# A change to a kernel

A Trainium2 kernel in raw Bass. Each change is traced through the code before it is run; then its result is given, and at the end why.

## The inputs

From the reference program:

~~~python
kernel_name = 'mk_decoder_preln_d2_seqx_r4_5f9f77'
~~~

The reference program's inputs, by name, type and shape:

~~~text
x: float32 [8, 112, 512]
ctx_2048: float32 [8, 375, 512]
mask_BxS2_ik0: int32 [8, 375]
mask_BxS2_bk0: bool [8, 375]
L0_attn_wq: float32 [512, 512]
L0_attn_bq: float32 [512]
L0_attn_wk: float32 [512, 512]
L0_attn_bk: float32 [512]
L0_attn_wv: float32 [512, 512]
L0_attn_bv: float32 [512]
L0_attn_wo: float32 [512, 512]
L0_attn_bo: float32 [512]
L0_xattn_Wq: float32 [512, 512]
L0_xattn_bq: float32 [512]
L0_xattn_Wk: float32 [512, 512]
L0_xattn_bk: float32 [512]
L0_xattn_Wv: float32 [512, 512]
L0_xattn_bv: float32 [512]
L0_xattn_Wo: float32 [512, 512]
L0_xattn_bo: float32 [512]
L0_xattn_ln_gamma: float32 [512]
L0_xattn_ln_beta: float32 [512]
L0_xattn_residual_scale: float32 []
L0_ffn_ln1_w: float32 [512]
L0_ffn_ln2_w: float32 [512]
L0_ffn_Wq: float32 [512, 4096]
L0_ffn_Wk: float32 [512, 512]
L0_ffn_Wv: float32 [512, 512]
L0_ffn_Wo: float32 [4096, 512]
L0_ffn_Wr: float32 [512, 32]
L0_ffn_expert_bias: float32 [32]
L0_ffn_Wg: float32 [32, 512, 256]
L0_ffn_Wu: float32 [32, 512, 256]
L0_ffn_Wd: float32 [32, 256, 512]
L0_ffn_Wsg: float32 [512, 256]
L0_ffn_Wsu: float32 [512, 256]
L0_ffn_Wsd: float32 [256, 512]
L1_attn_Wq: float32 [512, 512]
L1_attn_Wk: float32 [512, 512]
L1_attn_Wv: float32 [512, 512]
L1_attn_Wo: float32 [512, 512]
L1_attn_learnable_bias: float32 [32, 256]
L1_attn_softmax_offset: float32 [32]
L1_xattn_norm_w: float32 [512]
L1_xattn_wq: float32 [512, 512]
L1_xattn_wk: float32 [512, 512]
L1_xattn_wv: float32 [512, 512]
L1_xattn_wo: float32 [512, 512]
L1_xattn_wg: float32 [512, 512]
L1_ffn_w_gate: float32 [2048, 512]
L1_ffn_w_up: float32 [2048, 512]
L1_ffn_w_down: float32 [512, 2048]
~~~

## The kernel

This version passes the check below. Parts that the changes do not touch are left out, as marked.

~~~python
import math
from collections import namedtuple
from contextlib import ExitStack, contextmanager
import numpy as np
import concourse.bass as bass
from concourse import mybir
F32 = mybir.dt.float32
F32R = mybir.dt.float32r
BF16 = mybir.dt.bfloat16
I32 = mybir.dt.int32
U8 = mybir.dt.uint8
ALU = mybir.AluOpType
# ... lines 13 to 15 left out
B, S, D = 8, 112, 512
# ... lines 17 to 27 left out
E_MOE, TOPK, EI = 32, 8, 256
NC = EI // P
# ... lines 30 to 38 left out
RING = 5
# ... lines 40 to 47 left out
EW = 2 * KC * EI + NC * D
# ... lines 49 to 51 left out
PW = EW // NP_
# ... lines 53 to 117 left out
class Norm:
# ... lines 119 to 148 left out
    def roots(self, pool, b):
# ... lines 150 to 153 left out
        if self.kind == "ln_rms":
            pool.wait_ge(self.rstd_done, b + 1)
            pool.tensor_tensor(ssq, rstd, rstd, ALU.mult).then_inc(self.ssq_done, 1)
            pool.wait_ge(self.ssq_done, 2 * b + 1)
            pool.tensor_tensor(ssq, ssq, self.mv[:, b, 1:2], ALU.mult).then_inc(self.ssq_done, 1)
# ... lines 159 to 162 left out
    def rows(self, dve, b):
        dve.wait_ge(self.rstd_done, b + 1)
        dve.tensor_scalar(self.h[:, b, :], self.src[:, b, :], self.mv[:, b, 0:1], self.rstd[:, b:b + 1],
                          ALU.subtract, ALU.mult).then_inc(self.h_done, 1)
        if self.kind == "ln_rms":
            dve.wait_ge(self.rrms_done, b + 1)
            dve.wait_ge(self.h_done, b + 1)
            dve.scalar_tensor_tensor(self.y[:, b, :], self.h[:, b, :], self.rrms[:, b:b + 1], self.w,
                                     ALU.mult, ALU.mult).then_inc(self.y_done, 1)
# ... lines 172 to 197 left out
    def vector(self, dve):
# ... lines 199 to 226 left out
        for b in range(NT):
            dve.tensor_scalar(h[:, b, :], src[:, b, :], mv[:, b, 0:1], rstd[:, b:b + 1],
                              ALU.subtract, ALU.mult).then_inc(self.h_done, 1)
# ... lines 230 to 274 left out
def project(nc, g, norm, name, w_dram, M, out, weights, bias=None, scale=None, rope=None, value=None, also=None,
            early=None, meanwhile=None, parts=None, spill=None, needs=None,
            halve=None, attend=None):
    with ExitStack() as ctx:
        def sb(n, shape, dt=F32):
            return ctx.enter_context(nc.sbuf_tensor(f"{name}_{n}", shape, dt))
# ... lines 281 to 399 left out
        def _(pool):
# ... lines 401 to 412 left out
            def body(i, last):
# ... lines 414 to 417 left out
                for u in range(2):
                    if not last:
                        split_low(i + 1, u)
                    for t in range(NH if rope else 0):
                        r = 2 * u + t
                        pool.wait_ge(swap_done, 8 * i + 2 * r + 2)
                        pool.tensor_tensor(tokens(turned[:, r, :]), tokens(turned[:, r, :]), table(rope[1]),
                                           ALU.mult).then_inc(sin_done, 1)
# ... lines 426 to 437 left out
        def _(dve):
# ... lines 439 to 442 left out
            def body(i, last):
                for u in range(2):
                    for t in range(NH):
# ... lines 446 to 450 left out
                        if rope:
# ... lines 452 to 455 left out
                            dve.tensor_tensor(tokens(cosd[:, r, :]), tokens(bank_of(i, r)[:, 0:HT]), table(rope[0]),
                                              ALU.mult).then_inc(cos_done, 1)
                        elif bias is not None:
                            dve.tensor_scalar(dst, bank_of(i, r)[:, 0:HT], bias[:, 2 * i + u:2 * i + u + 1], scale or 1.0,
                                              ALU.add, ALU.mult).then_inc(out_done, 1)
                        else:
                            dve.tensor_scalar(dst, bank_of(i, r)[:, 0:HT], scale or 1.0, None,
                                              ALU.mult).then_inc(out_done, 1)
# ... lines 464 to 523 left out
def self_attention(nc, g, block, sem, v_lo_done, out_done, all_out, halves_done, name, low, x, qT, kT, v, v_parts, heads, scale,
                   bias, wo_dram, tables_dram, v_bias=None, wo_bias=None, sink=None, bias_in=None, halves=None, q_even=None,
                   following=None):
    SG = heads // 16
# ... lines 528 to 533 left out
    def sb(n, shape, dt=F32):
        made = nc.alloc_sbuf_tensor_at(f"{name}_{n}", shape, dt, offset=at[0])
        at[0] = (at[0] + 4 * math.prod(shape[1:]) + 31) // 32 * 32
        return made
# ... lines 538 to 640 left out
    def _(dve):
        def scale_bias_max(n, j):
# ... lines 643 to 645 left out
            dve.scalar_tensor_tensor(s_rows[:, n % 2, j, :, 0:S],
                                     ps_s[j][0:S, 0:4 * S].rearrange("p (h s) -> p h s", h=4), scale,
                                     bias(n % SG, j), ALU.mult, ALU.add).then_inc(sr_done, 1)
# ... lines 649 to 655 left out
        def heads_out(b):
# ... lines 657 to 660 left out
            for to, at in ring_parts(b):
                o = dve.tensor_tensor(oT[:, :, to], by_head(ps_o[:, 0:KC * S])[:, :, at], r_T[:, :, at], ALU.mult)
# ... lines 663 to 702 left out
        for n in range(N):
# ... lines 704 to 706 left out
            ends = n % SG == SG - 1
            if ends:
                few_inverses(b)
            for j in range(4):
                if n + 2 < N:
                    scale_bias_max(n + 2, j)
                if ends and j == 0:
                    heads_out(b)
            if ends and b:
# ... lines 716 to 816 left out
def cross_attention(nc, g, name, x, qT, ctx_dram, context, w_hi, w_lo, wo_dram, kind, k_bias=None, v_bias=None,
# ... lines 818 to 821 left out
    with ExitStack() as ctx:
        def sb(n, shape, dt=F32):
            return ctx.enter_context(nc.sbuf_tensor(f"{name}_{n}", shape, dt))
# ... lines 825 to 858 left out
        assert nc.sbuf_base <= (ROWS_AT if clip else GATE_AT - 4 * EW), (name, nc.sbuf_base, ROWS_AT if clip else GATE_AT - 4 * EW)
# ... lines 860 to 947 left out
        def _(dve):
            def keys_values(b, m):
# ... lines 950 to 963 left out
                else:
                    dve.tensor_scalar(v[:, b % 2, c, :], ps_kv[n % 2][0:CW, :], mask_cols[:, b * CK + c:b * CK + c + 1],
                                      None, ALU.mult).then_inc(kv_done, 1)
# ... lines 967 to 995 left out
            def heads_out(b):
# ... lines 997 to 1006 left out
                for to, at in ring_parts(b):
                    o = dve.tensor_tensor(oT[:, :, to], by_head(ps_o[:, 0:KC * S])[:, :, at], r_T[:, :, at], ALU.mult)
                o.then_inc(oT_done, 1)
            def rows_of(b):
                dve.wait_ge(y_done, b + 1)
                if clip:
                    dve.scalar_tensor_tensor(y_rows[:, :], ps_y[:, :], norm.rs, norm.bo_rs,
                                             ALU.mult, ALU.add).then_inc(rows_done, 1)
                else:
                    dve.tensor_tensor(y_rows[:, :], ps_y[:, :], gate[:, b, :], ALU.mult).then_inc(rows_done, 1)
            def add(b):
                dve.wait_ge(rows_done, b + 1)
                if clip:
# ... lines 1020 to 1024 left out
                    dve.scalar_tensor_tensor(scaled[:, :], y_rows[:, :], mv[:, 0:1], norm.gamma,
                                             ALU.subtract, ALU.mult).then_inc(sc_done, 1)
                else:
                    dve.tensor_tensor(x[:, b, :], x[:, b, :], y_rows[:, :], ALU.add).then_inc(add_done, 1)
            def finish(b):
                if clip:
# ... lines 1031 to 1033 left out
                    dve.scalar_tensor_tensor(x[:, b, :], scaled[:, :], rstd[:, 0:1], x[:, b, :], ALU.mult, ALU.add
# ... lines 1035 to 1289 left out
def group_attention(nc, g, name, x2, q, kT, v_parts, weights, wq_dram, wo_dram, rope, causal, refill):
# ... lines 1291 to 1297 left out
    with ExitStack() as ctx:
        def sb(n, shape, dt=F32):
            return ctx.enter_context(nc.sbuf_tensor(f"{name}_{n}", shape, dt))
# ... lines 1301 to 1390 left out
        def _(pool):
# ... lines 1392 to 1397 left out
            def sine(i):
# ... lines 1399 to 1401 left out
                pool.tensor_tensor(tokens(turned[:, i % 2, :]), tokens(turned[:, i % 2, :]), table(rope[1]),
                                   ALU.mult).then_inc(sin_done, 1)
# ... lines 1404 to 1407 left out
            def probabilities(n, u):
                pool.wait_ge(r_done, 2 * n + u + 1)
                pool.tensor_tensor(p_at(n, u), p_at(n, u), r_den[:, deep(n), u, :].unsqueeze(2).broadcast_to([S, 4, S]),
                                   ALU.mult).then_inc(pn_done, 1)
# ... lines 1412 to 1494 left out
        def _(dve):
            def cosine(i):
# ... lines 1497 to 1502 left out
                dve.tensor_tensor(tokens(q[:, m, t * HT:(t + 1) * HT]), tokens(ps_q[i % 2][:, 0:HT]), table(rope[0]),
                                  ALU.mult).then_inc(cos_done, 1)
# ... lines 1505 to 1517 left out
            def scale_mask_max(n, u):
# ... lines 1519 to 1521 left out
                dve.scalar_tensor_tensor(p_at(n, u), heads(score_bank(n, u)[0:S]), scale, causal, ALU.mult,
# ... lines 1523 to 1640 left out
                    if k == NT - 1 and h % 2 and h < GQ - 1:
                        y.then_inc(wo_free, 1)
                if to_head == GQ:
                    y.then_inc(y_done, 1)
            for i in range(GQ + 1):
                query(i)
            scores(0)
            for i in range(GQ + 1, LEAD):
                query(i)
            for n in range(N):
                if n < DEEP:
                    for u in range(2):
                        turn(n, u)
                query(unit_a(n))
                tiles_now = list(full_at(n))
                if n + 2 >= DEEP:
                    tiles_now = [(grp, k, at, at + GQ // 2) for grp, k, _, _ in tiles_now for at in (0, GQ // 2)]
                    out_rows(*tiles_now.pop(0))
                for m in softmax_in(n):
                    scores(m)
                if n + 1 >= DEEP:
                    values(n)
                for now in tiles_now:
                    out_rows(*now)
                if n + 1 < DEEP:
                    values(n)
                elif n + 1 < N:
                    for u in range(2):
                        turn(n + 1, u)
                query(unit_b(n))
            out_rows(NG - 1, NT - 1, 0, GQ)
def moe(nc, g, name, x, x_back, x2, w, wr_dram, bias, consts_dram, w_dram, rows_dram, sums_dram):
    with ExitStack() as ctx:
        def sb(n, shape, dt=F32):
            return ctx.enter_context(nc.sbuf_tensor(f"{name}_{n}", shape, dt))
        sem = ctx.enter_context(semaphores(nc, name))
        front_at = (nc.sbuf_base + 31) // 32 * 32
        scT = sb("scT", [E_MOE, T])
        score = sb("score", [P, NT, E_MOE])
        biased = sb("biased", [P, NT, E_MOE])
        replaced = sb("replaced", [P, NT, E_MOE])
        part = sb("part", [P, NT, E_MOE])
        key = sb("key", [P, NT, E_MOE])
        sb("spare_words", [P, 32])
        after_scores = (nc.sbuf_base + 31) // 32 * 32
        mc = sb("consts", [P, NMCONST])
        wr = sb("wr", [P, KC, E_MOE])
        largest = sb("largest", [P, NT, TOPK])
        assert NMCONST + KC * E_MOE + NT * TOPK >= HR
        assert 4 * (T + 5 * NT * E_MOE + 32) >= 4 * (2 * KC * P + 2 * D)
        bT = nc.alloc_sbuf_tensor_at(f"{name}_bT", [P, 2, KC, P], F32, offset=front_at)
        yb = nc.alloc_sbuf_tensor_at(f"{name}_yb", [P, 2, D], F32, offset=front_at + 4 * 2 * KC * P)
        y = sb("y", [P, NT, D])
        hT = sb("hT", [P, KC, T])
        shared = sb("shared", [P, EW])
        ring = sb("ring", [P, (RING + 1) * EW])
        mv = sb("mv", [P, NT, 2])
        ms = sb("ms", [P, NT])
        rrms = sb("rrms", [P, NT])
        total = sb("total", [P, NT])
        r_total = sb("r_total", [P, NT])
        chosen = sb("chosen", [P, NT, E_MOE], BF16)
        before = sb("before", [P, P], BF16)
        steps = sb("steps", [E_MOE, 2 * E_MOE], BF16)
        ones = sb("ones16", [P, P], BF16)
        over = sb("over", [E_MOE, T // HP])
        nb = sb("nb", [E_MOE, 1])
        nb16 = sb("nb16", [E_MOE, P], BF16)
        first = sb("first", [P, E_MOE])
        place = sb("place", [P, NT, TOPK])
        blk = sb("blk", [P, NT, TOPK])
        row = sb("row", [P, NT, TOPK])
        ended = sb("ended", [E_MOE, 1])
        past = sb("past", [E_MOE, NHC], BF16)
        etab = sb("etab", [1, NHC], I32)
        used = sb("used", [E_MOE, 1])
        used16 = sb("used16", [E_MOE, 2], BF16)
        rank = sb("rank", [E_MOE, 1])
        ranked = sb("ranked", [E_MOE, E_MOE], BF16)
        id16 = sb("id16", [E_MOE, 2], BF16)
# ... lines 1721 to 1727 stand in the diff
        one_row = sb("one_row", [P, 4, TOPK, P], F32R)
        one_blk = sb("one_blk", [P, 4, TOPK, NBC], F32R)
        assert 4 * TOPK * (P + NBC) >= 2 * EW
        upper = nc.alloc_sbuf_tensor_at(f"{name}_upper", [P, 2, EW], F32, offset=upper_at)
        spare = sb("spare", [P, NBC])
        idx = sb("idx", [P, NBC], I32)
        upper_idx = sb("upper_idx", [HP, NBC], I32)
        rows = [sb(f"slot_rows{i}", [P, HR]) for i in range(NR - 1)]
        rows.append(nc.alloc_sbuf_tensor_at(f"{name}_slot_rows{NR - 1}", [P, HR], F32, offset=after_scores))
        zero = rows[2][:, :]
        silu = sb("silu", [P, 2, EI])
        prod = sb("prod", [P, 2, EI])
        aT = sb("aT", [P, 2, NC, P])
        ps_n, ps_r = g.bank[0:4], g.bank[4:6]
        ps_gu, ps_a, ps_d, ps_t = g.bank[0:2], g.bank[2], g.bank[3:5], g.bank[5:7]
        ps_c, ps_l = g.bank[5], g.bank[7]
        ps_pos = ps_c[:, 0:NT * E_MOE].rearrange("p (b e) -> p b e", b=NT)
        ps_cnt = ps_c[0:E_MOE, 256:258]
        ps_start = ps_c[:, 260:260 + 2 * E_MOE]
        ps_end = ps_c[0:E_MOE, 328:330]
        ps_etab = ps_c[0:E_MOE, 332:332 + NHC]
        ps_rank = ps_c[0:E_MOE, 332 + NHC:334 + NHC]
        ps_rtab = g.bank[6][0:2, 0:NHC]
        ps_order = g.bank[6][0:2, 160:160 + E_MOE]
        ps_ends = g.bank[6][0:2, 192:192 + E_MOE]
        ps_used = g.bank[6][0:2, 224:224 + E_MOE]
        halves = (slice(0, HP), slice(HP, P))
        def mconst(n):
            return mc[:, MCONSTS[n][0]:MCONSTS[n][0] + MCONSTS[n][1]]
        LOADS = (NT + 1) // 2
        (consts_in, wr_in, shared_in, ring_in, rows_set, tail_set, share_set, sums_set) = map(sem, (
            "consts_in", "wr_in", "shared_in", "ring_in", "rows_set", "tail_set", "share_set", "sums_set"))
        early_in = [sem(f"early_in{h}") for h in range(LOADS)]
        late_in = [sem(f"late_in{h}") for h in range(LOADS)]
        rows_in = [sem(f"rows_in{i}") for i in range(NR)]
        summed = [sem(f"summed{i}") for i in range(4)]
        odd_in, odd_first, odd_done = map(sem, ("odd_in", "odd_first", "odd"))
        (zero_set, c16_done, aggr_done, sq_done, ms_done, rrms_done, y_done, tr_done, hT_done, x_done) = map(sem, (
            "zero", "c16", "aggr", "sq", "ms", "rrms", "y", "tr", "hT", "x"))
        (sc_done, scT_done, sct_done, sig_done, step, pos_done, nb_step, start_done, key_step, etab_done,
         or_done, list_done, idx_done) = map(sem, (
             "sc", "scT", "sct", "sig", "step", "pos", "nb_step", "start", "key_step", "etab", "or",
             "list", "idx"))
        (gu_done, silu_done, prod_done, at_done, aT_done, dn_done, add_done) = map(sem, (
            "gu", "silu", "prod", "at", "aT", "dn", "add"))
        (bt_done, bT_done, yb_done, upper_done) = map(sem, ("bt", "bT", "yb", "upper"))
        (tab_step, rank_mm, tab_mm, tabs_done, ob_done, row_done, first_sum, total_sum) = map(sem, (
            "tab_step", "rank_mm", "tab_mm", "tabs", "ob", "row", "first_sum", "total_sum"))
        block = ctx.enter_context(nc.Block())
        STEP_MASK = 2 * NT + 2
        STEP_SHARE = 2 * NT + 6
        def sums_of(n):
            return n % 2 if n < NBLK - TAIL else 0
        def pairs_in(at, n):
            return sum(sums_of(m) == at for m in range(n))
        def load_even(e, i, into, arrived):
            e.wait_ge(summed[i], 16 * pairs_in(0, NBLK))
            for h in range(LOADS):
                to = min(2 * h + 2, NT)
                e.dma_start(into[:, 2 * h:to, :],
                            sums_dram[i][2 * h * P:to * P, :].rearrange("(b s) d -> s b d", s=P)
                            ).then_inc(arrived[h], 16)
        def unit_of(b):
            return b if b < FRONT else NBLK + b
        def added_by(u):
            return min(u + 1, FRONT) + max(u - FRONT - NBLK + 1, 0)
        @block.sync
        def _(sp):
            sp.dma_start(wr[:, :, :], wr_dram).then_inc(wr_in, 16)
            sp.dma_start(mc[:, :], consts_dram).then_inc(consts_in, 16)
            sp.dma_start(shared[:, :], w_dram[E_MOE]).then_inc(shared_in, 16)
            sp.wait_ge(zero_set, 1)
            sp.dma_start(rows_dram[T:TROWS, :], zero).then_inc(tail_set, 16)
            for i in range(4):
                sp.dma_start(sums_dram[i].rearrange("(a p) d -> p a d", p=P),
                             zero[:, 0:D].unsqueeze(1).broadcast_to([P, TROWS // P, D])).then_inc(sums_set, 16)
            for b in range(NT):
                sp.wait_ge(y_done, b + 1)
                sp.dma_start(rows_dram[tile(b), 0:D], y[:, b, :]).then_inc(rows_set, 16)
            sp.wait_ge(step, STEP_SHARE)
            sp.dma_start(rows_dram[0:T, D:HR].rearrange("(b s) e -> s b e", b=NT), score[:, :, :]).then_inc(share_set, 16)
            sp.wait_ge(tabs_done, 4)
            for r in range(E_MOE):
                if r >= RING:
                    last = sp.value_load(ends[0:1, r - RING:r - RING + 1], min_val=0, max_val=NBLK)
                expert = sp.value_load(order[0:1, r:r + 1], min_val=0, max_val=E_MOE - 1)
                at = sp.value_load(slots_at[0:1, r:r + 1], min_val=0, max_val=RING * EW)
                if r:
                    sp.wait_ge(ring_in, 16 * r)
                if r >= RING:
                    sp.wait_ge(dn_done, last + FRONT)
                sp.dma_start(ring[:, bass.ds(at, EW)], w_dram[bass.ds(expert, 1)].squeeze(0)).then_inc(ring_in, 16)
# ... lines 1820 to 1860 left out
        def _(act):
# ... lines 1862 to 1901 left out
            def upper_slot(n):
                rank = act.value_load(rtab[0:1, 2 * n + 1:2 * n + 2], min_val=0, max_val=E_MOE - 1)
                slot = act.snap(rank % RING * EW)
# ... lines 1905 to 1912 left out
            def copy_upper_down(n, slot):
                if n >= 2:
                    act.wait_ge(dn_done, FRONT + n - 1)
                act.activation(upper[:, n % 2, 2 * KC * EI:EW], ring[:, bass.ds(slot + 2 * KC * EI, NC * D)],
# ... lines 1917 to 1923 left out
            act.wait_ge(tabs_done, 4)
# ... lines 1925 to 1952 left out
        def _(dve):
            def prod_shared(b):
                u = unit_of(b)
                dve.wait_ge(silu_done, u + 1)
                if u >= 2:
                    dve.wait_ge(at_done, u - 1)
                dve.tensor_tensor(prod[:, u % 2, :], ps_gu[u % 2][:, EI:2 * EI], silu[:, u % 2, :],
                                  ALU.mult).then_inc(prod_done, 1)
            def add_shared(b):
                u = unit_of(b)
                dve.wait_ge(dn_done, u + 1)
                dve.wait_ge(x_done, b + 1)
                if b >= FRONT:
                    dve.wait_ge(odd_done, b + 1)
                dve.tensor_tensor(x[:, b, :], ps_d[u % 2][:, :], x[:, b, :], ALU.add).then_inc(add_done, 1)
            def rows_of(b):
                if b >= 4:
                    dve.wait_ge(list_done, b - 3)
                dve.tensor_tensor(one_blk[:, b % 4], mconst("count")[:, 0:NBC].unsqueeze(1).broadcast_to([P, TOPK, NBC]),
                                  blk[:, b, :].unsqueeze(2).broadcast_to([P, TOPK, NBC]), ALU.is_equal).then_inc(ob_done, 1)
                dve.tensor_tensor(one_row[:, b % 4], mconst("count")[:, 0:P].unsqueeze(1).broadcast_to([P, TOPK, P]),
                                  row[:, b, :].unsqueeze(2).broadcast_to([P, TOPK, P]), ALU.is_equal).then_inc(row_done, 1)
            def choose():
                dve.wait_ge(sig_done, 1)
                dve.tensor_tensor(biased[:, :, :], score[:, :, :], bias.unsqueeze(1).broadcast_to([P, NT, E_MOE]),
                                  ALU.add).then_inc(step, 1)
                dve.wait_ge(step, 1)
                for b in range(NT):
                    dve.max(largest[:, b, :], biased[:, b, :]).then_inc(step, 1)
                for b in range(NT):
                    dve.wait_ge(step, 2 + b)
                    dve.match_replace(replaced[:, b, :], largest[:, b, :], biased[:, b, :], NEG).then_inc(step, 1)
                dve.wait_ge(step, 1 + 2 * NT)
                dve.tensor_tensor(chosen[:, :, :], biased[:, :, :], replaced[:, :, :], ALU.not_equal).then_inc(step, 1)
                dve.wait_ge(step, STEP_MASK)
                dve.tensor_tensor(part[:, :, :], chosen[:, :, :], score[:, :, :], ALU.mult).then_inc(step, 1)
                dve.wait_ge(step, STEP_MASK + 1)
                dve.tensor_reduce(total[:, :], part[:, :, :], AX_X, ALU.add).then_inc(step, 1)
                dve.wait_ge(step, STEP_MASK + 2)
                dve.reciprocal(r_total[:, :], total[:, :]).then_inc(step, 1)
                dve.wait_ge(step, STEP_MASK + 3)
                dve.tensor_tensor(score[:, :, :], part[:, :, :], r_total[:, :].unsqueeze(2).broadcast_to([P, NT, E_MOE]),
                                  ALU.mult).then_inc(step, 1)
            def count_blocks():
                dve.wait_ge(pos_done, 1)
                dve.tensor_copy(nb[:, :], ps_cnt[:, 0:1]).then_inc(nb_step, 1)
                dve.wait_ge(nb_step, 1)
                dve.tensor_scalar(over[:, :], mconst("halves")[0:E_MOE], nb[:, 0:1], None, ALU.is_lt).then_inc(nb_step, 1)
                dve.wait_ge(nb_step, 2)
                dve.tensor_reduce(nb[:, :], over[:, :], AX_X, ALU.add).then_inc(nb_step, 1)
                dve.wait_ge(nb_step, 3)
                dve.tensor_copy(nb16[:, :], nb[:, :].broadcast_to([E_MOE, P])).then_inc(nb_step, 1)
                dve.tensor_scalar(used[:, :], nb[:, :], 0.5, None, ALU.is_gt).then_inc(tab_step, 1)
                dve.tensor_scalar(used16[:, :], nb[:, :].broadcast_to([E_MOE, 2]), 0.5, None, ALU.is_gt).then_inc(tab_step, 1)
            def places():
                dve.wait_ge(start_done, 1)
                dve.tensor_scalar(first[:, :], ps_start[:, 0:E_MOE], float(HP), 1.0, ALU.mult, ALU.add).then_inc(key_step, 1)
                dve.tensor_copy(ended[:, :], ps_end[:, 0:1]).then_inc(nb_step, 1)
                dve.tensor_copy(ended16[:, :], ps_end[:, 0:2]).then_inc(tab_step, 1)
                dve.tensor_copy(rank[:, :], ps_rank[:, 0:1]).then_inc(tab_step, 1)
                dve.wait_ge(key_step, 1)
                dve.tensor_tensor(key[:, :, :], ps_pos, first[:, :].unsqueeze(1).broadcast_to([P, NT, E_MOE]),
                                  ALU.add).then_inc(key_step, 1)
                dve.wait_ge(nb_step, 5)
                dve.tensor_scalar(past[:, :], mconst("count")[0:E_MOE, 0:NHC], ended[:, 0:1], None,
                                  ALU.is_ge).then_inc(nb_step, 1)
                dve.wait_ge(tab_step, 4)
                dve.tensor_scalar(ranked[:, :], mconst("count")[0:E_MOE, 0:E_MOE], rank[:, 0:1], used[:, 0:1],
                                  ALU.is_equal, ALU.mult).then_inc(tab_step, 1)
                dve.wait_ge(key_step, 2)
                dve.tensor_tensor(key[:, :, :], key[:, :, :], chosen[:, :, :], ALU.mult).then_inc(key_step, 1)
                dve.wait_ge(key_step, 3)
                for b in range(NT):
                    dve.max(place[:, b, :], key[:, b, :]).then_inc(key_step, 1)
                dve.wait_ge(key_step, 3 + NT)
                dve.tensor_scalar(place[:, :, :], place[:, :, :], 1.0, None, ALU.subtract).then_inc(key_step, 1)
                dve.wait_ge(key_step, 4 + NT)
                dve.tensor_scalar(blk[:, :, :], place[:, :, :], 1.0 / P, 0.498, ALU.mult, ALU.subtract).then_inc(key_step, 1)
                dve.wait_ge(key_step, 5 + NT)
                dve.tensor_scalar(blk[:, :, :], blk[:, :, :], 12582912.0, 12582912.0, ALU.add, ALU.subtract
                                  ).then_inc(key_step, 1)
                dve.wait_ge(key_step, 6 + NT)
                dve.scalar_tensor_tensor(row[:, :, :], blk[:, :, :], -float(P), place[:, :, :], ALU.mult, ALU.add
                                         ).then_inc(key_step, 1)
# ... lines 2037 to 2047 stand in the diff
            def indices():
                dve.wait_ge(list_done, NT)
                dve.tensor_scalar(spare[:, :], ps_l[:, 0:NBC], 0.0, mconst("spare"), ALU.is_equal, ALU.mult
                                  ).then_inc(idx_done, 1)
                dve.wait_ge(idx_done, 1)
                dve.scalar_tensor_tensor(idx[:, :], ps_l[:, 0:NBC], -1.0, spare[:, :], ALU.add, ALU.add
                                         ).then_inc(idx_done, 1)
                dve.scalar_tensor_tensor(upper_idx[:, :], ps_l[HP:P, 0:NBC], -1.0, spare[HP:P, :], ALU.add, ALU.add
                                         ).then_inc(idx_done, 1)
            for b in range(NT):
                dve.bn_aggr(mv[:, b, :], g.stats[:, b, :]).then_inc(aggr_done, 1)
            dve.wait_ge(aggr_done, NT)
            dve.tensor_tensor(ms[:, :], mv[:, :, 0], mv[:, :, 0], ALU.mult).then_inc(sq_done, 1)
            dve.wait_ge(sq_done, 1)
            dve.scalar_tensor_tensor(ms[:, :], ms[:, :], 1e-5, mv[:, :, 1], ALU.add, ALU.add).then_inc(ms_done, 1)
            dve.memset(ones[:, :], 1.0).then_inc(c16_done, 1)
            dve.wait_ge(rrms_done, 1)
            for b in range(NT):
                dve.scalar_tensor_tensor(y[:, b, :], x2[:, b, :], rrms[:, b:b + 1], w, ALU.mult, ALU.mult
                                         ).then_inc(y_done, 1)
            dve.wait_ge(consts_in, 16)
            dve.tensor_copy(before[:, :], mconst("before")).then_inc(c16_done, 1)
            dve.tensor_copy(steps[:, :], mconst("steps")[0:E_MOE]).then_inc(c16_done, 1)
            dve.tensor_copy(id16[:, :], mconst("id")[0:E_MOE]).then_inc(c16_done, 1)
            choose()
            prod_shared(0)
            count_blocks()
            prod_shared(1)
            add_shared(0)
            places()
            prod_shared(2)
            rows_of(0)
            rows_of(1)
            prod_shared(3)
            for b in range(2, NT):
                rows_of(b)
            indices()
            add_shared(1)
            prod_shared(4)
            add_shared(2)
            add_shared(3)
            add_shared(4)
            def prod_block(n):
                u = FRONT + n
                expert = [dve.value_load(etab[0:1, 2 * n + i:2 * n + i + 1], min_val=0, max_val=E_MOE - 1) for i in range(2)]
                dve.wait_ge(silu_done, u + 1)
                dve.wait_ge(at_done, u - 1)
                for i, now in enumerate(halves):
                    p = dve.scalar_tensor_tensor(prod[now, u % 2, :], ps_gu[u % 2][now, EI:2 * EI],
                                                 rows[n % NR][now, bass.ds(expert[i] + D, 1)], silu[now, u % 2, :],
                                                 ALU.mult, ALU.mult)
                p.then_inc(prod_done, 1)
            def collect_y(n):
                dve.wait_ge(dn_done, FRONT + n + 1)
                if n >= 2:
                    at = sums_of(n - 2)
                    dve.wait_ge(summed[2 * at], 16 * pairs_in(at, n - 1))
                    dve.wait_ge(summed[2 * at + 1], 16 * pairs_in(at, n - 1))
                dve.tensor_copy(yb[:, n % 2, :], ps_d[(FRONT + n) % 2][:, :]).then_inc(yb_done, 1)
            def collect_block(n):
                u = FRONT + n
                dve.wait_ge(at_done, u + 1)
                dve.wait_ge(dn_done, u - 1)
                dve.tensor_copy(aT[:, u % 2], ps_a[:, u % 2 * EI:(u % 2 + 1) * EI].rearrange("p (c s) -> p c s", c=NC)
                                ).then_inc(aT_done, 1)
            def add_odd(b):
                dve.wait_ge(odd_in, 32)
                dve.wait_ge(x_done, NT)
                if b < FRONT:
                    dve.wait_ge(add_done, b + 1)
                dve.tensor_tensor(x[:, b, :], x[:, b, :], y[:, b, :], ALU.add).then_inc(odd_first, 1)
                dve.wait_ge(odd_first, b + 1)
                dve.tensor_tensor(x[:, b, :], x[:, b, :], x2[:, b, :], ALU.add).then_inc(odd_done, 1)
            for n in range(NBLK):
                prod_block(n)
                if n:
                    collect_y(n - 1)
                collect_block(n)
                if n >= NBLK - 3:
                    for b in range(3 * (n - NBLK + 3), min(3 * (n - NBLK + 3) + 3, NT)):
# ... lines 2128 to 2149 left out
        def _(pe):
# ... lines 2151 to 2249 left out
            pe.wait_ge(tab_step, 2)
# ... lines 2251 to 2253 left out
            pe.wait_ge(tab_step, 5)
# ... lines 2255 to 2257 left out
            pe.matmul(ps_ends, ended16[:, :], ranked[:, :], start=True, stop=True)
# ... lines 2259 to 2275 left out
            pe.wait_ge(tabs_done, 4)
# ... lines 2277 to 2279 left out
            def slot_of(n):
                rank = pe.value_load(rtab[0:1, 2 * n:2 * n + 1], min_val=0, max_val=E_MOE - 1)
                return pe.snap(rank % RING * EW), pe.snap(rank * 16 + 16)
# ... lines 2283 to 2301 left out
def experts(nc, g, norm, name, w_dram, E, x, a_hi, weights, out):
    U = NH * NC
    early_tiles, late_tiles = range(0, HT // P), range(HT // P, NT)
    with ExitStack() as ctx:
        def sb(n, shape, dt=F32):
            return ctx.enter_context(nc.sbuf_tensor(f"{name}_{n}", shape, dt))
# ... lines 2308 to 2316 left out
        assert nc.sbuf_base <= GATE_AT - 4 * EW
# ... lines 2318 to 2380 left out
        def _(dve):
# ... lines 2382 to 2385 left out
            def unit(e, slot, n):
                t, c = divmod(n, NC)
                dve.wait_ge(silu_done, U * e + n + 1)
                dve.tensor_tensor(prod[:, c, :], ps_u[c][:, 0:HT], silu[:, c, :], ALU.mult).then_inc(prod_done, 1)
# ... lines 2390 to 2478 left out
def program(nc, a, out):
    with ExitStack() as ctx:
        def sb(n, shape, dt=F32):
            return ctx.enter_context(nc.sbuf_tensor(n, shape, dt))
        g = Shared()
        g.bank = [ctx.enter_context(nc.psum_tensor(f"bank{i}", [P, 512], F32)) for i in range(8)]
# ... lines 2485 to 2495 left out
        x_mask = sb("x_mask", [CW, B * CK], I32)
# ... lines 2497 to 2528 left out
        def small_parts(dve):
            dve.memset(g.ones[:, :], 1.0).then_inc(ready, 1)
            dve.wait_ge(loaded, 16 * 4)
            dve.tensor_scalar(x_high[:, :], x_mask[:, :], 0.5, 100.0, ALU.is_gt, ALU.mult).then_inc(ready, 1)
# ... lines 2533 to 2535 left out
            dve.tensor_scalar(bo_rs[:, :], g.row("x_bo"), rs[:, 0:1], None, ALU.mult).then_inc(ready, 1)
# ... lines 2537 to 2545 left out
        def expert_weights(st, name, raw):
            return (raw,
                    st.enter_context(nc.sbuf_tensor(f"{name}_w_hi", [P, 2, EW], F32R)),
                    st.enter_context(nc.sbuf_tensor(f"{name}_w_lo", [P, 2, EW], F32R)))
# ... lines 2550 to 2616 left out
        with ExitStack() as st:
# ... lines 2618 to 2624 left out
            with transposed(nc, g, "b"), value_parts(nc, "b") as v_parts, ExitStack() as w:
# ... lines 2626 to 2628 left out
                def mask_to_bias(dve):
                    dve.wait_ge(y_mask_in, 32)
                    dve.tensor_scalar(y_bias[:, :], y_mask_row[:, :], 1.0, -NEG, ALU.subtract, ALU.mult)
# ... lines 2632 to 2644 left out
        with ExitStack() as st:
# ... lines 2646 to 2658 left out
            z_raw = nc.alloc_sbuf_tensor_at("z_raw", [P, EW], F32, offset=GATE_AT - 4 * EW)
# ... lines 2660 to 2685 left out
def packed(i):
# ... lines 2687 to 2725 left out
    put_m("own", np.tile((np.arange(E_MOE) % RING - RING)[None, :], (P, 1)).astype(np.float32))
# ... lines 2727 to 2778 left out
~~~

## The check

Each version is built for the chip and then run in the instruction-level simulator with its race detector on. The run must end, and the outputs must be finite and agree with the reference within bounds. A version can fail by a data race, a semaphore race, a deadlock, NaN or inf, wrong values, a read of memory that it has not written, or a refusal by the build. The simulator fills memory that was never written with NaN and refuses most reads of bytes that still belong to an earlier tile. The race detector takes semaphore waits and drains, with what follows from them, as order. Queue order serves between TensorE's matmuls and transposes, except in the row-tile case below; on another engine it does not order a compute instruction's write after an earlier compute instruction's read, whatever the distance. It also counts as data races, when nothing orders them, two engines on one PSUM bank and 32-partition quadrant, reads included; two matmuls from different row tiles of one tiling mode into one bank and quadrant; and two Pool instructions in which different Q7 cores both read or both write the same 16 partitions, the cores being counted from each operand's start partition. A wait on an engine's compute instruction covers its earlier compute instructions. Most reads of SBUF or PSUM bytes last written under another tensor's name are refused, padding included.

## Change 1, to the kernel above

~~~diff
--- before.py
+++ after.py
@@ -1721,7 +1721,8 @@
         ended16 = sb("ended16", [E_MOE, 2], BF16)
         rtab = sb("rtab", [1, NHC], I32)
         order = sb("order", [1, E_MOE], I32)
-        ends = sb("ends", [1, E_MOE], I32)
+        ends = sb("ends", [1, E_MOE - RING], I32)
+        lasts = sb("lasts", [1, E_MOE - RING])
         to_slot = sb("to_slot", [1, E_MOE])
         slots_at = sb("slots_at", [1, E_MOE], I32)
         upper_at = (nc.sbuf_base + 31) // 32 * 32
@@ -2037,11 +2038,12 @@
                 dve.wait_ge(tab_mm, 1)
                 dve.tensor_scalar(to_slot[:, :], ps_used[0:1, :], float(EW), None, ALU.mult).then_inc(tab_step, 1)
                 dve.tensor_copy(order[:, :], ps_order[0:1, :]).then_inc(tabs_done, 1)
-                dve.tensor_scalar(ends[:, :], ps_ends[0:1, :], 0.5, 0.25, ALU.mult, ALU.add).then_inc(tabs_done, 1)
                 dve.wait_ge(tab_step, 6)
+                dve.tensor_tensor(lasts[:, :], ps_ends[0:1, 0:E_MOE - RING], to_slot[:, RING:E_MOE], ALU.mult).then_inc(tab_step, 1)
                 dve.tensor_tensor(to_slot[:, :], to_slot[:, :], mconst("own")[0:1, :], ALU.mult).then_inc(tab_step, 1)
                 dve.tensor_scalar(rtab[:, :], ps_rtab[0:1, :], float(E_MOE - 1), None, ALU.min).then_inc(tabs_done, 1)
-                dve.wait_ge(tab_step, 7)
+                dve.wait_ge(tab_step, 8)
+                dve.tensor_scalar(ends[:, :], lasts[:, :], 0.5 / EW, 0.25, ALU.mult, ALU.add).then_inc(tabs_done, 1)
                 dve.tensor_scalar(slots_at[:, :], to_slot[:, :], float(RING * EW), None, ALU.add).then_inc(tabs_done, 1)
                 dve.tensor_scalar(etab[:, :], ps_etab[0:1, :], float(E_MOE - 1), None, ALU.min).then_inc(etab_done, 1)
                 dve.wait_ge(key_step, 7 + NT)
~~~

### Trace

1. The diff, hunk by hunk.
- Hunk 1: `ends` shrinks from [1, 32] to [1, E_MOE - RING] = [1, 27] I32; a new fp32 tensor `lasts` [1, 27] is allocated; `to_slot`, `slots_at` and `upper_at` move.
- Hunk 2: the early `ends` write from `ps_ends` goes. A new VectorE `tensor_tensor` writes `lasts` from `ps_ends[0:1, 0:27]` (bank 6) and `to_slot[:, 5:32]` and increments `tab_step`. The wait `tab_step` 7 becomes 8. `ends` is now written from `lasts` after that wait and increments `tabs_done`.

2. Space and bounds. Rows go from 128 bytes (`ends`) to 108 + 108 bytes, about 100 bytes more per partition. SP reads `ends[0:1, r - RING:r - RING + 1]` for r = 5..31: r = 5 gives column 0, r = 18 column 13, r = 31 column 26. All lie inside the 27 columns, and `ends[:, :]` writes all of them.

3. Operands. The new `tensor_tensor` has one PSUM input and one SBUF input, both at partition 0, shape [1, 27], fp32, with an SBUF output. The Trainium skill, "PSUM — Partial Sum Buffer", allows a VectorE instruction one PSUM tensor input, which is what it has. `ps_ends` is columns 192..223 of bank 6; the slice is 192..218. The read follows `dve.wait_ge(tab_mm, 1)` as the removed read did; the matmul that increments `tab_mm` is left out.

4. `tab_step` counted. `count_blocks` gives 1 and 2 (`used`, `used16`); `places` gives 3 and 4 (`ended16`, `rank`) and 5 (`ranked`). The first `to_slot` write gives 6, matching `dve.wait_ge(tab_step, 6)`. `lasts` gives 7 and the in-place `to_slot` multiply gives 8. The wait for 8 needs every increment, so `lasts` is complete before `ends` reads it and `to_slot` before `slots_at` reads it. The printed TensorE waits are at 2 and 5, below the new increment. Every wait can be met.

5. `tabs_done` counted. `order`, `rtab`, `ends` and `slots_at` each add one, still four. SP, ScalarE and TensorE wait for 4, so their `value_load`s follow all four writes. The removed line carried no wait, and its increment only moved.

6. Does the `lasts` read of `to_slot` follow the first write? That write increments `tab_step` to 6, and `dve.wait_ge(tab_step, 6)` stands directly before the read. Read after write is closed.

7. Does anything order that read before the next write of the same bytes? The two lines are adjacent:
`dve.tensor_tensor(lasts[:, :], ps_ends[0:1, 0:E_MOE - RING], to_slot[:, RING:E_MOE], ALU.mult).then_inc(tab_step, 1)`
`dve.tensor_tensor(to_slot[:, :], to_slot[:, :], mconst("own")[0:1, :], ALU.mult).then_inc(tab_step, 1)`
The first reads `to_slot` columns 5..31, bytes 20..127 of partition 0. The second writes columns 0..31, bytes 0..127. The only wait in front of the second is the one for 6, met before the `lasts` instruction was issued; no wait for 7 and no drain lies between. The check's rule is that queue order on an engine other than TensorE does not order a compute instruction's write after an earlier compute instruction's read at any distance. The Trainium skill, "VectorE: DVE Perf Modes", also warns that the per-op pipeline flush is not a data-visibility fence. In the earlier version nothing else read `to_slot` between the wait for 6 and this write. The pair is a write after read without order, in straight-line code that every run of `moe` executes.

8. Values, with the read taken first. `to_slot` holds `ps_used` × EW. The `ps_used` matmul is left out; by `used` it is taken as 1 for an occupied rank and 0 otherwise. For occupied rank r, `ends[r-5]` = end × EW × 0.5/EW + 0.25 = 0.5·end + 0.25, the old formula up to a small rounding. With end = 4 this is 2.25 and with end = 5 it is 2.75, both a quarter away from a whole or half value. For an unoccupied rank it is 0.25, so `last` = 0 and SP waits only for `dn_done` ≥ FRONT. Its slot is `at` = 0 + RING·EW, the sixth ring slot, which `rank % RING * EW` never selects. Successive loads into it are ordered by `sp.wait_ge(ring_in, 16 * r)`. The weaker wait exposes no live weights.

9. Neighbours. `ends` and `slots_at` read different tensors after the wait for 8 and write different tensors; `rtab` and `etab` are unaffected.

10. Weighing. The build should accept the operands, both semaphore counts balance, and the values hold on the program-order schedule. One fault remains: the unordered read and overwrite of `to_slot` columns 5..31 from step 7, present on every schedule and met while the tables are built, before any SP ring load. The run is expected to stop there with a data race.

Verdict before the run: it fails with a data race (chance of passing: 5 in 100).

### Result

The version failed with a data race.

~~~text
RaceCondition: Single-core race (core 0)
WRITE(m_to_slot) without proper synchronization with prior op READ(m_to_slot) which is DVE instruction #1212, but this WRITE is only synchronized with DVE instructions through #1210.
Prior Instruction I-17614 : DVE TensorTensor wait:S[m_tab_step]>=6 out=[dt.float32@m_lasts_set:[[27, 1], [1, 27]]] in=[dt.float32@bank6_set+192:[[512, 1], [1, 27]], dt.float32@m_to_slot_set+5:[[32, 1], [1, 27]]] op=AluOpType.mult  update:S[m_tab_step]++1
Current Instruction I-17615 : DVE TensorTensor out=[dt.float32@m_to_slot_set:[[32, 1], [1, 32]]] in=[dt.float32@m_to_slot_set:[[32, 1], [1, 32]], dt.float32@m_consts_set+360:[[392, 1], [1, 32]]] op=AluOpType.mult  update:S[m_tab_step]++1
~~~

## Trying a fix

Step 7 found it: I-17614 reads `m_to_slot_set+5`, 27 columns, and I-17615 overwrites all 32 unordered after #1212, being synchronized only through #1210. A repair can make the `own` multiply wait for the `lasts` increment, which takes `tab_step` to 7.

~~~diff
--- before.py
+++ after.py
@@ -2041,4 +2041,5 @@
                 dve.wait_ge(tab_step, 6)
                 dve.tensor_tensor(lasts[:, :], ps_ends[0:1, 0:E_MOE - RING], to_slot[:, RING:E_MOE], ALU.mult).then_inc(tab_step, 1)
+                dve.wait_ge(tab_step, 7)
                 dve.tensor_tensor(to_slot[:, :], to_slot[:, :], mconst("own")[0:1, :], ALU.mult).then_inc(tab_step, 1)
                 dve.tensor_scalar(rtab[:, :], ps_rtab[0:1, :], float(E_MOE - 1), None, ALU.min).then_inc(tabs_done, 1)
~~~

The wait for 7 is met only when the `lasts` read has completed, so the multiply follows it. No increment is added: the multiply still gives 8, and the later wait for 8 stands. The remaining risk is a fault hidden behind the first one, in the earlier ring loads of unoccupied ranks or in left-out lines that rest on their old `dn_done` wait. Those loads go to the sixth slot, so that risk is small. Chance of passing: 91 in 100.

The patched version passed the check.

The pass confirms that one added wait, with no new increment, removes the race and that no second fault shows in the simulator; the patched version was not run on a chip. The patch cures the fault with just the order needed. It keeps the whole change. The wait for 7 is not the only possible repair: the check also takes a drain between the two instructions as order. That unoccupied ranks load into the sixth slot rests on the left-out `ps_used` matmul.

## Why change 1 failed

The deciding rule is the check's own: outside TensorE, queue order does not order a compute instruction's write after an earlier compute instruction's read, whatever the distance. Before the change the in-place multiply followed the wait for the first `to_slot` write, and no other instruction read the tile in between.

Harm on a chip is not settled: the Trainium skill, "VectorE: DVE Perf Modes", measures stale data for a same-engine read after write, a different order of events.

The trace in hindsight. Step 7 decided it, with the byte ranges and the missing wait both named before the run. Its skill citation concerns read after write; the check's rule carried the finding. Steps 3 and 8 rested on a left-out matmul (the one that increments `tab_mm` and fills `ps_used`). The pass of the patched version agrees, in the simulator, with the counts of steps 4 and 5, the operands of step 3 and the values of step 8.

To carry over. When a new compute instruction on an engine other than TensorE reads an intermediate value of a tile that a later instruction of that engine overwrites, at whatever distance, check that a drain or a wait that covers the reader stands between the two. For such a compute reader the wait may be on the reader's own increment or on that of a later compute instruction of the engine; a wait placed after the overwrite orders only the later consumers.
